# GNN phase: neighbour-score broadcast moved to split float32r matmuls, with the b2 row and small constants re-housed to make room

A Trainium2 kernel in raw Bass, reviewed for correctness before it was run.

## The reference

~~~python
import numpy as np
import jax
import jax.numpy as jnp
def _softmax(x, axis=-1):
    return jax.nn.softmax(x, axis=axis)
def _gelu(x):
    return jax.nn.gelu(x, approximate=True)
def _silu(x):
    return jax.nn.silu(x)
def _sigmoid(x):
    return jax.nn.sigmoid(x)
def _layernorm(x, axis=-1, eps=1e-05):
    m = jnp.mean(x, axis=axis, keepdims=True)
    v = jnp.var(x, axis=axis, keepdims=True)
    return (x - m) / jnp.sqrt(v + eps)
def _scatter_add(tgt, idx, src, axis=0):
    return tgt.at[idx].add(src)
def _segment_sum(src, seg, n):
    return jax.ops.segment_sum(src, seg, n)
kernel_name = 'mk_adj_ffn_d2_adj_r2_1b211c'
def setup_inputs(seed: int=0):
    np.random.seed(seed)
    _w = jnp.asarray
    def _rec_inputs():
        import jax
        import jax.numpy as jnp
        _gk = jax.random.key(seed)
        x = 7.22e-05 + 1 * jax.random.normal(jax.random.fold_in(_gk, 1), (32, 256, 256), jnp.float32)
        _w = (1.0 + jnp.arange(256, dtype=jnp.float32)) ** (-0.5)
        _w = _w / _w.mean()
        _pij = jnp.clip(0.0625 * _w[:, None] * _w[None, :], 0.0, 1.0)
        _a = jax.random.uniform(jax.random.fold_in(_gk, 2), (32, 256, 256)) < _pij
        adj = _a.astype(jnp.int32)
        return (x, adj)
    x, adj = _rec_inputs()
    def _L0_gnn_setup():
        import jax, jax.numpy as jnp
        import numpy as np
        EMBED_DIM = 256
        N_HEADS = 8
        HEAD_DIM = EMBED_DIM // N_HEADS
        NEG_INF = -1000000000.0
        key = jax.random.key(seed)
        ks = jax.random.split(key, 10)
        bs, n_agents = (64, 128)
        inputs = jax.random.normal(ks[0], (bs, n_agents, EMBED_DIM), dtype=jnp.float32)
        adj = jax.random.randint(ks[1], (bs, n_agents, n_agents), 0, 2, dtype=jnp.int32)
        s = 1.0 / np.sqrt(EMBED_DIM)
        Wq = jax.random.normal(ks[2], (EMBED_DIM, EMBED_DIM), dtype=jnp.float32) * s
        Wk = jax.random.normal(ks[3], (EMBED_DIM, EMBED_DIM), dtype=jnp.float32) * s
        Wv = jax.random.normal(ks[4], (EMBED_DIM, EMBED_DIM), dtype=jnp.float32) * s
        Wo = jax.random.normal(ks[5], (EMBED_DIM, EMBED_DIM), dtype=jnp.float32) * s
        bq = jnp.zeros((EMBED_DIM,), jnp.float32)
        bk = jnp.zeros((EMBED_DIM,), jnp.float32)
        bv = jnp.zeros((EMBED_DIM,), jnp.float32)
        bo = jnp.zeros((EMBED_DIM,), jnp.float32)
        return {'inputs': inputs, 'adj': adj, 'Wq': Wq, 'bq': bq, 'Wk': Wk, 'bk': bk, 'Wv': Wv, 'bv': bv, 'Wo': Wo, 'bo': bo}
    _L0_gnn_all = _L0_gnn_setup()
    _L0_gnn_in = {k: v for k, v in _L0_gnn_all.items() if k in ('Wq', 'bq', 'Wk', 'bk', 'Wv', 'bv', 'Wo', 'bo')}
    del _L0_gnn_all
    def _L0_ffn_setup():
        import jax, jax.numpy as jnp
        import numpy as np
        INPUT_SIZE = 256
        HIDDEN_SIZE = 256
        key = jax.random.key(seed)
        ks = jax.random.split(key, 9)
        B, T, I, H = (64, 256, INPUT_SIZE, HIDDEN_SIZE)
        scale = 1.0 / np.sqrt(I + H)
        x = jax.random.normal(ks[0], (B, T, I), dtype=jnp.float32)
        def lin(kw, kb):
            W = jax.random.uniform(kw, (I + H, H), minval=-scale, maxval=scale, dtype=jnp.float32)
            b = jax.random.uniform(kb, (H,), minval=-scale, maxval=scale, dtype=jnp.float32)
            return (W, b)
        W_f, b_f = lin(ks[1], ks[2])
        W_i, b_i = lin(ks[3], ks[4])
        W_c, b_c = lin(ks[5], ks[6])
        W_o, b_o = lin(ks[7], ks[8])
        return {'x': x, 'W_f': W_f, 'b_f': b_f, 'W_i': W_i, 'b_i': b_i, 'W_c': W_c, 'b_c': b_c, 'W_o': W_o, 'b_o': b_o}
    _L0_ffn_all = _L0_ffn_setup()
    _L0_ffn_in = {k: v for k, v in _L0_ffn_all.items() if k in ('W_f', 'b_f', 'W_i', 'b_i', 'W_c', 'b_c', 'W_o', 'b_o')}
    del _L0_ffn_all
    def _L1_gnn_setup():
        import jax, jax.numpy as jnp
        import numpy as np
        L = 3
        D = 256
        B, N = (8, 512)
        EPS = 1e-05
        def layernorm(x, gamma, beta):
            mu = jnp.mean(x, axis=-1, keepdims=True)
            var = jnp.var(x, axis=-1, keepdims=True)
            return (x - mu) * jax.lax.rsqrt(var + EPS) * gamma + beta
        key = jax.random.key(seed)
        ks = jax.random.split(key, 12)
        s = 1.0 / np.sqrt(D)
        node_features = jax.random.normal(ks[0], (B, N, D), dtype=jnp.float32)
        adjacency_matrix = jax.random.randint(ks[1], (B, N, N), 0, 2, dtype=jnp.int32)
        return {'node_features': node_features, 'adjacency_matrix': adjacency_matrix, 'attn_w': jax.random.normal(ks[2], (L, 2 * D), dtype=jnp.float32) * (1.0 / np.sqrt(2 * D)), 'attn_b': jax.random.normal(ks[3], (L,), dtype=jnp.float32) * 0.01, 'W1': jax.random.normal(ks[4], (L, D, 4 * D), dtype=jnp.float32) * s, 'b1': jnp.zeros((L, 4 * D), dtype=jnp.float32), 'W2': jax.random.normal(ks[5], (L, 4 * D, D), dtype=jnp.float32) * (1.0 / np.sqrt(4 * D)), 'b2': jnp.zeros((L, D), dtype=jnp.float32), 'g1': jnp.ones((L, D), dtype=jnp.float32), 'beta1': jnp.zeros((L, D), dtype=jnp.float32), 'g2': jnp.ones((L, D), dtype=jnp.float32), 'beta2': jnp.zeros((L, D), dtype=jnp.float32)}
    _L1_gnn_all = _L1_gnn_setup()
    _L1_gnn_in = {k: v for k, v in _L1_gnn_all.items() if k in ('attn_w', 'attn_b', 'W1', 'b1', 'W2', 'b2', 'g1', 'beta1', 'g2', 'beta2')}
    del _L1_gnn_all
    def _L1_ffn_setup():
        import jax, jax.numpy as jnp
        import numpy as np
        FP8_MAX = 448.0
        K, N = (256, 256)
        key = jax.random.key(seed)
        kx, kw = jax.random.split(key)
        x = jax.random.normal(kx, (8, 4096, K), dtype=jnp.float32)
        weight = jax.random.normal(kw, (K, N), dtype=jnp.float32) * 0.02
        return {'x': x, 'weight': weight}
    _L1_ffn_all = _L1_ffn_setup()
    _L1_ffn_in = {k: v for k, v in _L1_ffn_all.items() if k in ('weight',)}
    del _L1_ffn_all
    return {'x': x, 'adj': adj, 'L0_gnn_Wq': _L0_gnn_in['Wq'], 'L0_gnn_bq': _L0_gnn_in['bq'], 'L0_gnn_Wk': _L0_gnn_in['Wk'], 'L0_gnn_bk': _L0_gnn_in['bk'], 'L0_gnn_Wv': _L0_gnn_in['Wv'], 'L0_gnn_bv': _L0_gnn_in['bv'], 'L0_gnn_Wo': _L0_gnn_in['Wo'], 'L0_gnn_bo': _L0_gnn_in['bo'], 'L0_ffn_W_f': _L0_ffn_in['W_f'], 'L0_ffn_b_f': _L0_ffn_in['b_f'], 'L0_ffn_W_i': _L0_ffn_in['W_i'], 'L0_ffn_b_i': _L0_ffn_in['b_i'], 'L0_ffn_W_c': _L0_ffn_in['W_c'], 'L0_ffn_b_c': _L0_ffn_in['b_c'], 'L0_ffn_W_o': _L0_ffn_in['W_o'], 'L0_ffn_b_o': _L0_ffn_in['b_o'], 'L1_gnn_attn_w': _L1_gnn_in['attn_w'], 'L1_gnn_attn_b': _L1_gnn_in['attn_b'], 'L1_gnn_W1': _L1_gnn_in['W1'], 'L1_gnn_b1': _L1_gnn_in['b1'], 'L1_gnn_W2': _L1_gnn_in['W2'], 'L1_gnn_b2': _L1_gnn_in['b2'], 'L1_gnn_g1': _L1_gnn_in['g1'], 'L1_gnn_beta1': _L1_gnn_in['beta1'], 'L1_gnn_g2': _L1_gnn_in['g2'], 'L1_gnn_beta2': _L1_gnn_in['beta2'], 'L1_ffn_weight': _L1_ffn_in['weight']}
def reference(x, adj, L0_gnn_Wq, L0_gnn_bq, L0_gnn_Wk, L0_gnn_bk, L0_gnn_Wv, L0_gnn_bv, L0_gnn_Wo, L0_gnn_bo, L0_ffn_W_f, L0_ffn_b_f, L0_ffn_W_i, L0_ffn_b_i, L0_ffn_W_c, L0_ffn_b_c, L0_ffn_W_o, L0_ffn_b_o, L1_gnn_attn_w, L1_gnn_attn_b, L1_gnn_W1, L1_gnn_b1, L1_gnn_W2, L1_gnn_b2, L1_gnn_g1, L1_gnn_beta1, L1_gnn_g2, L1_gnn_beta2, L1_ffn_weight):
    import jax
    import jax.numpy as jnp
    def _L0_gnn_ref(inputs, adj, Wq, bq, Wk, bk, Wv, bv, Wo, bo):
        import jax, jax.numpy as jnp
        import numpy as np
        EMBED_DIM = 256
        N_HEADS = 8
        HEAD_DIM = EMBED_DIM // N_HEADS
        NEG_INF = -1000000000.0
        bs, n, _ = inputs.shape
        q = (inputs @ Wq + bq).reshape(bs, n, N_HEADS, HEAD_DIM)
        k = (inputs @ Wk + bk).reshape(bs, n, N_HEADS, HEAD_DIM)
        v = (inputs @ Wv + bv).reshape(bs, n, N_HEADS, HEAD_DIM)
        logits = jnp.einsum('bqhd,bkhd->bhqk', q, k) / np.sqrt(HEAD_DIM)
        mask = (adj > 0)[:, None, :, :]
        logits = jnp.where(mask, logits, NEG_INF)
        attn = jax.nn.softmax(logits, axis=-1)
        out = jnp.einsum('bhqk,bkhd->bqhd', attn, v).reshape(bs, n, EMBED_DIM)
        out = out @ Wo + bo
        return jax.nn.relu(out)
    def _L0_ffn_ref(x, W_f, b_f, W_i, b_i, W_c, b_c, W_o, b_o):
        import jax, jax.numpy as jnp
        import numpy as np
        INPUT_SIZE = 256
        HIDDEN_SIZE = 256
        B, T, I = x.shape
        H = W_f.shape[1]
        h0 = jnp.zeros((B, H), dtype=x.dtype)
        c0 = jnp.zeros((B, H), dtype=x.dtype)
        def step(carry, x_t):
            h_prev, c_prev = carry
            combined = jnp.concatenate((x_t, h_prev), axis=1)
            f_t = jax.nn.sigmoid(combined @ W_f + b_f)
            i_t = jax.nn.sigmoid(combined @ W_i + b_i)
            c_tilde = jnp.tanh(combined @ W_c + b_c)
            c_t = f_t * c_prev + i_t * c_tilde
            o_t = jax.nn.sigmoid(combined @ W_o + b_o)
            h_t = o_t * jnp.tanh(c_t)
            return ((h_t, c_t), h_t)
        _, hs = jax.lax.scan(step, (h0, c0), jnp.swapaxes(x, 0, 1))
        return jnp.swapaxes(hs, 0, 1)
    def _L1_gnn_ref(node_features, adjacency_matrix, attn_w, attn_b, W1, b1, W2, b2, g1, beta1, g2, beta2):
        import jax, jax.numpy as jnp
        import numpy as np
        L = 3
        D = 256
        B, N = (8, 512)
        EPS = 1e-05
        def layernorm(x, gamma, beta):
            mu = jnp.mean(x, axis=-1, keepdims=True)
            var = jnp.var(x, axis=-1, keepdims=True)
            return (x - mu) * jax.lax.rsqrt(var + EPS) * gamma + beta
        n = adjacency_matrix.shape[-1]
        mask = adjacency_matrix.astype(jnp.float32) + jnp.eye(n, dtype=jnp.float32) > 0
        x = node_features
        d = x.shape[-1]
        for l in range(attn_w.shape[0]):
            si = x @ attn_w[l, :d]
            sj = x @ attn_w[l, d:]
            scores = si[:, :, None] + sj[:, None, :] + attn_b[l]
            scores = jnp.where(scores >= 0, scores, 0.2 * scores)
            scores = jnp.where(mask, scores, -jnp.inf)
            attn = jax.nn.softmax(scores, axis=-1)
            agg = jnp.einsum('bij,bjd->bid', attn, x)
            h = layernorm(x + agg, g1[l], beta1[l])
            ff = jax.nn.gelu(h @ W1[l] + b1[l], approximate=False) @ W2[l] + b2[l]
            x = layernorm(h + ff, g2[l], beta2[l])
        return x
    def _L1_ffn_ref(x, weight):
        import jax, jax.numpy as jnp
        import numpy as np
        FP8_MAX = 448.0
        K, N = (256, 256)
        B, S, _ = x.shape
        x2d = x.reshape(-1, K)
        x_amax = jnp.max(jnp.abs(x2d))
        x_scale = FP8_MAX / jnp.maximum(x_amax, 1e-12)
        x_fp8 = jnp.clip(x2d * x_scale, -FP8_MAX, FP8_MAX).astype(jnp.float8_e4m3fn)
        w_amax = jnp.max(jnp.abs(weight))
        w_scale = FP8_MAX / jnp.maximum(w_amax, 1e-12)
        w_fp8 = jnp.clip(weight.T * w_scale, -FP8_MAX, FP8_MAX).astype(jnp.float8_e4m3fn)
        res = jnp.matmul(x_fp8.astype(jnp.float32), w_fp8.astype(jnp.float32).T)
        out = res * (1.0 / x_scale * (1.0 / w_scale))
        return out.reshape(B, S, N).astype(x.dtype)
    x = x + _L0_gnn_ref(_layernorm(x, axis=-1), adj, L0_gnn_Wq, L0_gnn_bq, L0_gnn_Wk, L0_gnn_bk, L0_gnn_Wv, L0_gnn_bv, L0_gnn_Wo, L0_gnn_bo)
    x = x + _L0_ffn_ref(_layernorm(x, axis=-1), L0_ffn_W_f, L0_ffn_b_f, L0_ffn_W_i, L0_ffn_b_i, L0_ffn_W_c, L0_ffn_b_c, L0_ffn_W_o, L0_ffn_b_o)
    x = x + _L1_gnn_ref(_layernorm(x, axis=-1), adj, L1_gnn_attn_w, L1_gnn_attn_b, L1_gnn_W1, L1_gnn_b1, L1_gnn_W2, L1_gnn_b2, L1_gnn_g1, L1_gnn_beta1, L1_gnn_g2, L1_gnn_beta2)
    x = x + _L1_ffn_ref(_layernorm(x, axis=-1), L1_ffn_weight)
    return x
_drawn_inputs = setup_inputs
def setup_inputs(seed=0):
    import zlib
    import numpy as np
    out = dict(_drawn_inputs(seed))
    spreads = {'L0_gnn_bq': (0.0, 0.355),
     'L0_gnn_bk': (0.0, 2.0),
     'L0_gnn_bv': (0.0, 0.1),
     'L0_gnn_bo': (0.0, 0.1),
     'L1_gnn_b1': (0.0, 0.1),
     'L1_gnn_b2': (0.0, 0.1),
     'L1_gnn_g1': (1.0, 0.2),
     'L1_gnn_beta1': (0.0, 0.1),
     'L1_gnn_g2': (1.0, 0.2),
     'L1_gnn_beta2': (0.0, 0.1)}
    factors = {'L0_ffn_W_f': 5.04,
     'L0_ffn_b_f': 58.8,
     'L0_ffn_W_i': 3.014,
     'L0_ffn_b_i': 51.448,
     'L0_ffn_W_o': 3.03,
     'L0_ffn_b_o': 47.338,
     'L1_gnn_attn_b': 64.0}
    for name, (base, spread) in spreads.items():
        noise = np.random.default_rng([zlib.crc32(name.encode()), seed]).standard_normal(out[name].shape)
        drawn = base * np.exp(spread * noise) if base else spread * noise
        out[name] = jnp.asarray(drawn.astype(out[name].dtype))
    for name, factor in factors.items():
        out[name] = (out[name] * factor).astype(out[name].dtype)
    return out
~~~

## The kernel before

This version passed the check below.

Parts that the change does not touch are left out, as marked.

~~~python
from contextlib import ExitStack
import numpy as np
import concourse.bass as bass
from concourse import mybir
F32 = mybir.dt.float32
BF16 = mybir.dt.bfloat16
I32 = mybir.dt.int32
ALU = mybir.AluOpType
ACT = mybir.ActivationFunctionType
AX = mybir.AxisListType
P = 128
B, N, D = 32, 256, 256
NT = N // P
KC = D // P
H, HD = 8, 32
HG = P // HD
L = 3
FF = 4 * D
MC = FF // P
EPS = 1e-5
MASKED = -1e30
GATES = 4
Q = 4
HQ = D // Q
SEG = 8
# ... lines 26 to 33 left out
def constants(nc, t):
    with ExitStack() as ctx:
        cleared = ctx.enter_context(nc.semaphore("cleared"))
        made = ctx.enter_context(nc.semaphore("made"))
        with nc.Block() as block:
            @block.gpsimd
            def _(pool):
                pool.memset(t.ident[:, :], 0.0).then_inc(cleared, 1)
                pool.memset(t.ones[:, :], 1.0)
                pool.memset(t.power[:, :], -0.5)
# ... lines 44 to 51 left out
def attention_phase(nc, t, a):
    with ExitStack() as ctx:
        def sb(name, shape, dt=F32):
            return ctx.enter_context(nc.sbuf_tensor("a_" + name, shape, dt))
        def ps(name):
            return ctx.enter_context(nc.psum_tensor("a_" + name, [P, 512], F32))
        def sem(name):
            return ctx.enter_context(nc.semaphore("a_" + name))
# ... lines 60 to 94 left out
        with nc.Block() as block:
# ... lines 96 to 113 left out
            def _(pool):
                def rsqrt1(b):
                    pool.wait_ge(mv1_done, b + 1)
                    pool.tensor_tensor(veps1[:, :, 0], mv1[:, :, 1], t.eps[:, :], ALU.add).then_inc(veps1_done, 1)
                    pool.wait_ge(veps1_done, b + 1)
                    pool.tensor_tensor(rstd1[:, :, 0], veps1[:, :, 0], t.power[:, :], ALU.pow).then_inc(rstd1_done, 1)
                def rsqrt2(b):
                    pool.wait_ge(mv2_done, b + 1)
                    pool.tensor_tensor(veps2[:, :, 0], mv2[:, :, 1], t.eps[:, :], ALU.add).then_inc(veps2_done, 1)
                    pool.wait_ge(veps2_done, b + 1)
                    pool.tensor_tensor(rstd2[:, :, 0], veps2[:, :, 0], t.power[:, :], ALU.pow).then_inc(rstd2_done, 1)
                rsqrt1(0)
                rsqrt1(1)
# ... lines 127 to 179 left out
            def _(dve):
# ... lines 181 to 190 left out
                def masks(b):
                    after(dve, scores_ps, b * H)
                    dve.tensor_scalar(mask[:, :], adj[:, :, :].rearrange("p t n -> p (t n)"), 0.0, MASKED,
                                      ALU.is_le, ALU.mult).then_inc(mask_done, 1)
                def moments1(b):
                    alone(dve, x_in, b * 16 + 16, passed)
# ... lines 197 to 215 left out
                def largest(b, h):
                    dve.wait_ge(scores_ps, b * H + h + 1)
                    dve.tensor_reduce(nmax[:, h, :], score_bank[h % 2][:, :].rearrange("p (t k) -> p t k", t=NT), AX.X,
                                      ALU.max, negate=True).then_inc(max_done, 1)
                def odd_out(b, h):
                    dve.wait_ge(turned_ps, b * H + h + 1)
                    after(dve, heads_ps, b * 2 + h // HG)
                    dve.tensor_copy(probsT[h % HG][:, :, :], turn_bank[1][:, :]).then_inc(odd_done, 1)
                def heads_out(b, g):
# ... lines 225 to 227 left out
                    dve.wait_ge(rden_done, b * 2 + g + 1)
                    dve.tensor_tensor(outT[:, g, :], head_bank[:, 0:N], rden[:, :], ALU.mult).then_inc(heads_done, 1)
                def residual(b):
                    dve.wait_ge(proj_ps, b + 1)
# ... lines 232 to 236 left out
                    dve.scalar_tensor_tensor(out=t.x[:, b, :, :], in0=gated[:, :, :], scalar=0.0, in1=t.x[:, b, :, :],
                                             op0=ALU.max, op1=ALU.add).then_inc(x_done, 1)
                def moments2(b):
                    alone(dve, x_done, b + 1, passed)
# ... lines 241 to 291 left out
                dve.wait_ge(rows_in, 4 * 16)
                dve.tensor_scalar(bqs_col[:, :], bq_col[:, :], HD ** -0.5, None, ALU.mult).then_inc(bqs_done, 1)
                graph(0, False, True)
                with dve.Fori(1, B - 1) as b:
# ... lines 296 to 302 left out
            def _(pe):
# ... lines 304 to 313 left out
                def turn_xn2(b):
                    pe.wait_ge(xn2_done, b + 1)
                    pe.wait_ge(even_done, (H // 2) * (min(b + 2, B) if isinstance(b, int) else b + 2))
                    turn(turn_bank[0], xn2).then_inc(xn2T_ps, 1)
                def queries(b, m):
# ... lines 319 to 434 left out
def lstm_phase(nc, t, a, hidden):
    with ExitStack() as ctx:
        def sb(name, shape, dt=F32):
            return ctx.enter_context(nc.sbuf_tensor("l_" + name, shape, dt))
        def sem(name):
            return ctx.enter_context(nc.semaphore("l_" + name))
# ... lines 441 to 448 left out
        gate_bank, o_bank = ([ctx.enter_context(nc.psum_tensor(f"l_{n}{i}", [P, 512], F32)) for i in range(2)] for n in "GO")
        CELL = 3
# ... lines 451 to 457 left out
        STEPS = 2 * SEG
        names = ("f", "i", "c", "o")
        n_weights = 16 * (GATES + GATES * KC * Q + GATES * Q)
        with nc.Block() as block:
            @block.sync
            def _(sp):
                for g, n in enumerate(names):
# ... lines 465 to 467 left out
                    for j in range(Q):
                        part = slice(j * B, (j + 1) * B)
                        for c in range(KC):
                            sp.dma_start(wh[part, c, g, :], rows[j, c]).then_inc(weights_in, 16)
                        sp.dma_start(bias[part, g, :], b[j * HQ:(j + 1) * HQ].partition_broadcast(B)).then_inc(weights_in, 16)
                with sp.Fori(0, N // STEPS) as s:
                    for half in range(2):
# ... lines 475 to 487 left out
            def _(pe):
                def step(n, u):
# ... lines 490 to 505 left out
                    for bank, gates, done in parts:
                        multiply(bank, gates, hT, wh, True).then_inc(done, 1)
                pe.sem_inc(xt_free, 2)
                pe.wait_ge(weights_in, n_weights)
# ... lines 510 to 527 left out
            def _(dve):
                def step(s, u):
# ... lines 530 to 533 left out
                    dve.wait_ge(cand_done, n + 1)
                    dve.tensor_tensor(fresh[:, :], fi[:, 1, :], cand[:, :], ALU.mult).then_inc(fresh_done, 1)
                    dve.wait_ge(fresh_done, n + 1)
                    dve.tensor_tensor(cell[:, :], kept[:, :], fresh[:, :], ALU.add).then_inc(cell_done, 1)
                    if u % SEG == 0:
                        dve.wait_ge(stored[half], s * Q * 16)
                    dve.wait_ge(og_done, n + 1)
                    dve.wait_ge(tanh_done, n + 1)
                    dve.tensor_tensor(hs[half][:, u % SEG, :], og[:, :], tanh_c[:, :], ALU.mult).then_inc(h_done, 1)
                    dve.wait_ge(h_done, n + 1)
                    dve.transpose(hT[:, :, :], hs[half][:, u % SEG, :]).then_inc(hT_done, 1)
# ... lines 545 to 547 left out
                    for u in range(STEPS):
                        step(s, u)
def gnn_phase(nc, t, a, hidden):
    with ExitStack() as ctx:
        def sb(name, shape, dt=F32):
            return ctx.enter_context(nc.sbuf_tensor("g_" + name, shape, dt))
        def ps(name):
            return ctx.enter_context(nc.psum_tensor("g_" + name, [P, 512], F32))
        def sem(name):
            return ctx.enter_context(nc.semaphore("g_" + name))
        small, used = sb("small", [P, 96]), []
        def tiny(*shape):
            n, at = int(np.prod(shape)), sum(used)
            used.append(n)
            part = small[:, at:at + n]
            return part if len(shape) == 1 else part.rearrange("p (t w) -> p t w", w=shape[1])
        w1, w2 = sb("w1", [P, KC, FF]), sb("w2", [P, MC, D])
        aw, aw_first = sb("aw", [P, 2, D]), sb("aw_first", [P, 2, D])
        g1_row, beta1_row, b2_row, g2_row, beta2_row = (
            sb(n, [P, D]) for n in ("g1_row", "beta1_row", "b2_row", "g2_row", "beta2_row"))
        g1_col, beta1_col, b1_col, ab_cols = tiny(KC), tiny(KC), tiny(MC), tiny(L)
        warm = tiny(NT)
        diag = sb("diag", [P, NT, P])
        own, top, lead = tiny(NT), tiny(NT), tiny(NT)
        most, shift, shift2 = tiny(NT), tiny(NT), tiny(NT)
        probs = sb("probs", [P, NT, N])
        total, rtotal = tiny(NT), tiny(NT)
        probsT = sb("probsT", [P, NT, N])
        r1, h, hT = sb("r1", [P, NT, D]), sb("h", [P, NT, D]), sb("hT", [P, KC, N])
        steep = r1
        product, entered_junk = r1, probs
        hs = probsT
        act1 = sb("act1", [P, MC, N])
        r2 = sb("r2", [P, NT, D])
        stats1, mv1, veps1, rstd1 = (tiny(NT, w) for w in (6, 2, 1, 1))
        stats3, mv3, veps3, rstd3 = (tiny(NT, w) for w in (6, 2, 1, 1))
        stats2, mv2, veps2, rstd2 = (tiny(NT, w) for w in (6, 2, 1, 1))
        score_bank, turn_bank, agg_bank, ff_bank = ps("S"), ps("T"), ps("A"), ps("F")
        hidden_bank = [ps(f"H{q}") for q in range(MC // 2)]
        NB = MC // 2
        att_in, net_in, finish_in = sem("att_in"), sem("net_in"), sem("finish_in")
        ATT_IN, NET_IN, FINISH_IN = 5 * 16, 2 * 16, 2 * 16
        w1_in, aw_in, aw_first_in, hs_in = sem("w1_in"), sem("aw_in"), sem("aw_first_in"), sem("hs_in")
        (entered_x, entered_stats, entered_mv, entered_veps, entered_rstd, entered_nodes, entered_product,
         entered_pair) = (sem("entered_" + n) for n in ("x", "stats", "mv", "veps", "rstd", "nodes", "product", "pair"))
        left_x, left_stats, left_mv, left_veps, left_rstd, left_nodes, left_most = (
            sem("left_" + n) for n in ("x", "stats", "mv", "veps", "rstd", "nodes", "most"))
        pair_done, nodes_done = sem("pair_done"), sem("nodes_done")
        (diag_done, scores_ps, own_done, top_done, lead_done, most_done, shift_done, exp_done, probs_done,
         rtotal_done, turned_ps, turned_done, agg_ps, r1_done, stats1_done, mv1_done, veps1_done, rstd1_done,
         norm1_done, hg_done, h_done, hT_ps, hT_done, hidden_ps, gelu_done, ff_ps, r2_done, stats2_done,
         mv2_done, veps2_done, rstd2_done, norm2_done, scaled_done, product_done) = (sem(n) for n in (
            "diag_done", "scores_ps", "own_done", "top_done", "lead_done", "most_done", "shift_done", "exp_done",
            "probs_done", "rtotal_done", "turned_ps", "turned_done", "agg_ps", "r1_done", "stats1_done", "mv1_done",
            "veps1_done", "rstd1_done", "norm1_done", "hg_done", "h_done", "hT_ps", "hT_done",
            "hidden_ps", "gelu_done", "ff_ps", "r2_done", "stats2_done", "mv2_done", "veps2_done", "rstd2_done",
            "norm2_done", "scaled_done", "product_done"))
        rows_done, warm_done = sem("rows_done"), sem("warm_done")
        def walk(eng, start, body, end):
            start((0, 0))
            body((0, 1), (0, 0), None, 2)
            with eng.Fori(1, B - 2) as b:
                body((0, b + 1), (0, b), (0, b - 1), b + 2)
            body((0, B - 1), (0, B - 2), (0, B - 3), None)
            for l in range(1, L):
                body((l, 0), (l - 1, B - 1), (l - 1, B - 2), None)
                body((l, 1), (l, 0), (l - 1, B - 1), None)
                with eng.Fori(1, B - 1) as b:
                    body((l, b + 1), (l, b), (l, b - 1), None)
            body(None, (L - 1, B - 1), (L - 1, B - 2), None)
            end((L - 1, B - 1))
        passed = sem("passed")
        with nc.Block() as block:
            @block.sync
            def _(sp):
                def load_hidden(e):
                    sp.dma_start(hs[:, :, :], hidden[e].rearrange("(t p) d -> p t d", p=P)).then_inc(hs_in, 16)
                load_hidden(0)
                sp.dma_start(aw_first[:, :, :], a["L1_gnn_attn_w"][0].rearrange("(s d) -> s d", s=2).partition_broadcast(P)
                             ).then_inc(aw_first_in, 16)
                sp.dma_start(ab_cols[:, :], a["L1_gnn_attn_b"].partition_broadcast(P)).then_inc(aw_first_in, 16)
                for l in range(L):
                    after(sp, hidden_ps, l * B * NB)
                    sp.dma_start(w1[:, :, :], a["L1_gnn_W1"][l].rearrange("(c p) n -> p c n", p=P)).then_inc(w1_in, 16)
                    after(sp, h_done, l * B)
                    after(sp, hT_done, l * B)
                    row = lambda name, dst, done: sp.dma_start(dst[:, :], a[name][l].partition_broadcast(P)).then_inc(done, 16)
                    row("L1_gnn_g1", g1_row, att_in)
                    row("L1_gnn_beta1", beta1_row, att_in)
                    row("L1_gnn_b2", b2_row, att_in)
                    with nc.allow_non_contiguous_dma(reason="columns"):
                        sp.dma_start(g1_col[:, :], a["L1_gnn_g1"][l].rearrange("(c p) -> p c", p=P)).then_inc(att_in, 16)
                        sp.dma_start(beta1_col[:, :], a["L1_gnn_beta1"][l].rearrange("(c p) -> p c", p=P)).then_inc(att_in, 16)
                    after(sp, ff_ps, l * B)
                    sp.dma_start(w2[:, :, :], a["L1_gnn_W2"][l].rearrange("(c p) n -> p c n", p=P)).then_inc(net_in, 16)
                    with nc.allow_non_contiguous_dma(reason="columns"):
                        sp.dma_start(b1_col[:, :], a["L1_gnn_b1"][l].rearrange("(c p) -> p c", p=P)).then_inc(net_in, 16)
                    after(sp, nodes_done, l * B)
                    row("L1_gnn_g2", g2_row, finish_in)
                    row("L1_gnn_beta2", beta2_row, finish_in)
                    if l < L - 1:
                        after(sp, pair_done, l * B)
                        sp.dma_start(aw[:, :, :], a["L1_gnn_attn_w"][l + 1].rearrange("(s d) -> s d", s=2
                                     ).partition_broadcast(P)).then_inc(aw_in, 16)
                    if l == 0:
                        sp.wait_ge(entered_x, 1)
                        load_hidden(1)
                        with sp.Fori(2, B) as e:
                            sp.wait_ge(agg_ps, e - 1)
                            load_hidden(e)
            @block.gpsimd
            def _(pool):
                def rsqrt1(l, b):
                    n = l * B + b
                    pool.wait_ge(mv1_done, n + 1)
                    pool.tensor_tensor(veps1[:, :, 0], mv1[:, :, 1], t.eps[:, :], ALU.add).then_inc(veps1_done, 1)
                    pool.wait_ge(veps1_done, n + 1)
                    pool.tensor_tensor(rstd1[:, :, 0], veps1[:, :, 0], t.power[:, :], ALU.pow).then_inc(rstd1_done, 1)
                def residual(l, b):
                    n = l * B + b
                    if isinstance(b, int) and b == 0:
                        pool.wait_ge(att_in, (l + 1) * ATT_IN)
                        pool.tensor_tensor(beta1_row[:, :], beta1_row[:, :], b2_row[:, :], ALU.add).then_inc(rows_done, 1)
                    pool.wait_ge(norm1_done, n + 1)
                    after(pool, r2_done, n)
                    for it in range(NT):
                        last = pool.tensor_tensor(h[:, it, :], r1[:, it, :], g1_row[:, :], ALU.mult)
                    last.then_inc(hg_done, 1)
                def residual_end(l, b):
                    n = l * B + b
                    pool.wait_ge(hg_done, n + 1)
                    pool.wait_ge(rows_done, l + 1)
                    for it in range(NT):
                        last = pool.tensor_tensor(h[:, it, :], h[:, it, :], beta1_row[:, :], ALU.add)
                    last.then_inc(h_done, 1)
                def rsqrt2(l, b):
                    n = l * B + b
                    pool.wait_ge(mv2_done, n + 1)
                    pool.tensor_tensor(veps2[:, :, 0], mv2[:, :, 1], t.eps[:, :], ALU.add).then_inc(veps2_done, 1)
                    pool.wait_ge(veps2_done, n + 1)
                    pool.tensor_tensor(rstd2[:, :, 0], veps2[:, :, 0], t.power[:, :], ALU.pow).then_inc(rstd2_done, 1)
                def scale(l, b):
                    n = l * B + b
                    pool.wait_ge(norm2_done, n + 1)
                    pool.wait_ge(finish_in, (l + 1) * FINISH_IN)
                    for it in range(NT):
                        last = pool.tensor_tensor(r2[:, it, :], r2[:, it, :], g2_row[:, :], ALU.mult)
                    last.then_inc(scaled_done, 1)
                def move(l, b):
# ... lines 697 to 701 left out
                def enter(e):
                    pool.wait_ge(hs_in, e * 16 + 16)
                    pool.tensor_tensor(t.x[:, e, :, :], t.x[:, e, :, :], hs[:, :, :], ALU.add).then_inc(entered_x, 1)
                def rsqrt_entered(e):
                    pool.wait_ge(entered_mv, e + 1)
                    pool.tensor_tensor(veps3[:, :, 0], mv3[:, :, 1], t.eps[:, :], ALU.add).then_inc(entered_veps, 1)
                    pool.wait_ge(entered_veps, e + 1)
                    pool.tensor_tensor(rstd3[:, :, 0], veps3[:, :, 0], t.power[:, :], ALU.pow).then_inc(entered_rstd, 1)
                def leave(b):
                    pool.wait_ge(nodes_done, (L - 1) * B + b + 1)
                    pool.tensor_tensor(t.x[:, b, :, :], t.x[:, b, :, :], t.nodes[:, b, :, :], ALU.add).then_inc(left_x, 1)
                def rsqrt_left(b):
                    pool.wait_ge(left_mv, b + 1)
                    pool.tensor_tensor(veps3[:, :, 0], mv3[:, :, 1], t.eps[:, :], ALU.add).then_inc(left_veps, 1)
                    pool.wait_ge(left_veps, b + 1)
                    pool.tensor_tensor(rstd3[:, :, 0], veps3[:, :, 0], t.power[:, :], ALU.pow).then_inc(left_rstd, 1)
                def start(at):
                    for e in range(2):
# ... lines 720 to 749 left out
            def _(act):
                def attend(l, b):
                    n = l * B + b
                    after(act, warm_done, n)
                    act.activation(warm[:, :], t.eps[:, :], ACT.Exp).then_inc(warm_done, 1)
                    act.wait_ge(shift_done, n + 1)
                    after(act, turned_ps, n)
                    after(act, hT_ps, n)
                    after(act, hg_done, n)
                    for it in range(NT):
                        act.activation(probs[:, it, :], score_bank[:, it * N:(it + 1) * N], ACT.Exp, bias=shift[:, it:it + 1])
                        last = act.activation(steep[:, it, :], score_bank[:, it * N:(it + 1) * N], ACT.Exp,
                                              bias=shift2[:, it:it + 1], scale=0.2)
                    last.then_inc(exp_done, 1)
# ... lines 764 to 769 left out
                        for i in range(2):
                            last = act.activation(act1[:, 2 * q + i, :], hidden_bank[q][:, i * N:(i + 1) * N], ACT.Gelu,
                                                  bias=b1_col[:, 2 * q + i:2 * q + i + 1])
                        last.then_inc(gelu_done, 1)
                def body(ahead, now, behind, entering):
                    if ahead:
                        attend(*ahead)
                    feed(*now)
                walk(act, lambda at: attend(*at), body, lambda at: None)
            @block.vector
            def _(dve):
                def as_neighbour(l, b):
                    n = l * B + b
                    pair = t.pair[:, b, :, :]
                    if l == 0:
                        dve.wait_ge(entered_pair, b + 1)
                    else:
                        dve.wait_ge(pair_done, n - B + 1)
                    after(dve, scores_ps, n)
                    for it in range(NT):
                        last = dve.tensor_scalar(diag[:, it, :], t.ident[:, :], pair[:, it, 1:2], None, ALU.mult)
                    last.then_inc(diag_done, 1)
                def largest(l, b):
                    n = l * B + b
                    dve.tensor_scalar(own[:, :], t.pair[:, b, :, 0], ab_cols[:, l:l + 1], None, ALU.add).then_inc(own_done, 1)
                    dve.wait_ge(scores_ps, n + 1)
                    dve.tensor_reduce(top[:, :], score_bank[:, :].rearrange("p (t k) -> p t k", t=NT), AX.X,
                                      ALU.max).then_inc(top_done, 1)
                    dve.wait_ge(top_done, n + 1)
                    dve.wait_ge(own_done, n + 1)
                    dve.tensor_tensor(lead[:, :], top[:, :], own[:, :], ALU.add).then_inc(lead_done, 1)
                    dve.wait_ge(lead_done, n + 1)
                    dve.scalar_tensor_tensor(out=most[:, :], in0=lead[:, :], scalar=0.2, in1=lead[:, :], op0=ALU.mult,
                                             op1=ALU.max).then_inc(most_done, 1)
                    dve.wait_ge(most_done, n + 1)
                    after(dve, exp_done, n)
                    dve.tensor_tensor(shift[:, :], own[:, :], most[:, :], ALU.subtract)
                    dve.scalar_tensor_tensor(out=shift2[:, :], in0=own[:, :], scalar=0.2, in1=most[:, :], op0=ALU.mult,
                                             op1=ALU.subtract).then_inc(shift_done, 1)
                def larger(l, b):
                    n = l * B + b
                    dve.wait_ge(exp_done, n + 1)
                    for it in range(NT):
                        last = dve.scalar_tensor_tensor(out=probs[:, it, :], in0=probs[:, it, :], scalar=1.0,
                                                        in1=steep[:, it, :], op0=ALU.mult, op1=ALU.max,
                                                        accum_out=total[:, it:it + 1])
                    last.then_inc(probs_done, 1)
                    dve.wait_ge(probs_done, n + 1)
                    dve.reciprocal(rtotal[:, :], total[:, :]).then_inc(rtotal_done, 1)
                def turned(l, b):
# ... lines 820 to 822 left out
                    if l == 0:
                        dve.wait_ge(entered_x, min(b + 2, B) if isinstance(b, int) else b + 2)
                    dve.tensor_copy(probsT[:, :, :], turn_bank[:, :]).then_inc(turned_done, 1)
                def norm1(l, b, meanwhile):
# ... lines 827 to 850 left out
                    dve.wait_ge(hT_ps, n + 1)
                    dve.wait_ge(att_in, (l + 1) * ATT_IN)
                    after(dve, hidden_ps, n * NB)
                    for c in range(KC):
# ... lines 855 to 857 left out
                def feed(l, b):
# ... lines 859 to 862 left out
                    dve.tensor_tensor(r2[:, :, :], ff_bank[:, :].rearrange("p (t d) -> p t d", t=NT), h[:, :, :],
                                      ALU.add).then_inc(r2_done, 1)
                    alone(dve, r2_done, n + 1, passed)
                    for it in range(NT):
# ... lines 867 to 888 left out
                def next_pair(l, b):
                    n = l * B + b
                    dve.wait_ge(nodes_done, n + 1)
                    dve.wait_ge(aw_in, (l + 1) * 16)
                    dve.wait_ge(entered_pair, b + 1) if l == 0 else dve.wait_ge(pair_done, n - B + 1)
                    pairs(b, aw, product, product_done, pair_done, n)
                def moments_entered(e):
# ... lines 896 to 922 left out
                def norm_left(b):
# ... lines 924 to 929 left out
                    dve.tensor_reduce(t.mosts[:, bass.ds(b, 1)], t.nodes[:, b, :, :], AX.XY, ALU.max,
                                      apply_absolute_value=True).then_inc(left_most, 1)
                def start(at):
                    dve.wait_ge(aw_first_in, 2 * 16)
# ... lines 934 to 942 left out
                def body(ahead, now, behind, entering):
# ... lines 944 to 964 left out
                    def meanwhile():
                        if entering is not None:
                            pair_entered(entering)
                        if leaving:
                            norm_left(behind[1])
                    if ahead:
                        norm1(*ahead, meanwhile)
                    else:
                        meanwhile()
                def end(at):
                    feed(*at)
                    norm2(*at)
                    moments_left(at[1])
                    norm_left(at[1])
                walk(dve, start, body, end)
            @block.tensor
            def _(pe):
                def scores(l, b):
                    n = l * B + b
                    pe.wait_ge(diag_done, n + 1)
                    after(pe, exp_done, n)
                    pe.matmul(score_bank[:, :], t.identb[:, :], t.gmask[:, b, :], start=True, stop=False,
                              skip_group_check=True)
                    for it in range(NT):
                        for jt in range(NT):
                            last = pe.matmul(score_bank[:, it * N + jt * P:it * N + (jt + 1) * P], t.ones[:, :].broadcast_to((P, P)),
                                             diag[:, jt, :], start=False, stop=True, skip_group_check=True)
                    last.then_inc(scores_ps, 1)
                def turn_probs(l, b):
                    n = l * B + b
                    pe.wait_ge(probs_done, n + 1)
                    after(pe, hT_done, n)
                    for jt in range(NT):
                        for it in range(NT):
                            last = pe.transpose(turn_bank[:, jt * N + it * P:jt * N + (it + 1) * P],
                                                probs[:, it, jt * P:(jt + 1) * P], t.ident[:, :])
                    last.then_inc(turned_ps, 1)
                def aggregate(l, b):
                    n = l * B + b
                    pe.wait_ge(turned_done, n + 1)
                    after(pe, r1_done, n)
                    for it in range(NT):
                        for jt in range(NT):
                            last = pe.matmul(agg_bank[:, it * D:(it + 1) * D], probsT[:, jt, it * P:(it + 1) * P],
                                             t.nodes[:, b, jt, :], start=(jt == 0), stop=(jt == NT - 1))
                    last.then_inc(agg_ps, 1)
                def turn_h(l, b):
# ... lines 1012 to 1066 left out
def last_phase(nc, t, a, out):
    STEP = float(2 ** 20)
    LEAST = 1.5 * 2 ** 14
    EXPONENT, HALF = 0x7F800000, 0x00400000
    U32 = mybir.dt.uint32
    with ExitStack() as ctx:
        def sb(name, shape, dt=F32):
            return ctx.enter_context(nc.sbuf_tensor("q_" + name, shape, dt))
        def sem(name):
            return ctx.enter_context(nc.semaphore("q_" + name))
# ... lines 1077 to 1084 left out
        turn_bank = [ctx.enter_context(nc.psum_tensor(f"q_T{i}", [P, 1024], BF16)) for i in range(2)]
        out_bank = [ctx.enter_context(nc.psum_tensor(f"q_O{i}", [P, 512], F32)) for i in range(2)]
# ... lines 1087 to 1091 left out
        G = B // 2
        with nc.Block() as block:
# ... lines 1094 to 1103 left out
            def _(pool):
                pool.wait_ge(most_done, 2)
                pool.partition_all_reduce(tops[:, :], most[:, :], P, bass.bass_isa.ReduceOp.max).then_inc(tops_done, 1)
                with pool.Fori(0, G) as g:
                    for i in range(2):
                        pool.wait_ge(sum_done[i], g + 1)
                        pool.wait_ge(turned_ps[i], g)
                        pool.tensor_tensor(xq[i][:, :, :], total[i][:, :, :], step_of[i][:, :, :], ALU.subtract).then_inc(xq_done[i], 1)
            @block.scalar
            def _(act):
# ... lines 1114 to 1138 left out
            def _(dve):
                dve.tensor_reduce(most[:, 0:1], t.mosts[:, :], AX.X, ALU.max).then_inc(most_done, 1)
                dve.wait_ge(weight_in, 16)
                dve.tensor_reduce(most[:, 1:2], weight[:, :, :], AX.XY, ALU.max, apply_absolute_value=True).then_inc(most_done, 1)
                dve.wait_ge(tops_done, 1)
                dve.tensor_scalar(floor[:, :], tops[:, :], 1e-12, None, ALU.max).then_inc(math_done, 1)
                dve.wait_ge(math_done, 1)
                dve.reciprocal(inv[:, :], floor[:, :]).then_inc(math_done, 1)
                dve.wait_ge(math_done, 2)
                dve.tensor_scalar(scale[:, :], inv[:, :], FP8_MAX, None, ALU.mult).then_inc(math_done, 1)
                dve.wait_ge(math_done, 3)
                dve.reciprocal(rscale[:, :], scale[:, :]).then_inc(math_done, 1)
                dve.wait_ge(math_done, 4)
                dve.tensor_tensor(oscale[:, 0:1], rscale[:, 0:1], rscale[:, 1:2], ALU.mult).then_inc(math_done, 1)
                dve.wait_ge(math_done, 5)
                dve.tensor_scalar(weight[:, :, :], weight[:, :, :], scale[:, 1:2], FP8_MAX, ALU.mult, ALU.min).then_inc(wchain, 1)
                dve.wait_ge(wchain, 1)
                dve.tensor_scalar(weight[:, :, :], weight[:, :, :], -FP8_MAX, None, ALU.max).then_inc(wchain, 1)
                dve.wait_ge(wchain, 2)
                dve.tensor_scalar(wstep[:, :, :].bitcast(U32), weight[:, :, :].bitcast(U32), EXPONENT, HALF,
                                  ALU.bitwise_and, ALU.bitwise_or).then_inc(wchain, 1)
                dve.wait_ge(wchain, 3)
                dve.tensor_scalar(wstep[:, :, :], wstep[:, :, :], STEP, LEAST, ALU.mult, ALU.max).then_inc(wchain, 1)
                dve.wait_ge(wchain, 4)
                dve.tensor_tensor(wsum[:, :, :], weight[:, :, :], wstep[:, :, :], ALU.add).then_inc(wchain, 1)
                dve.wait_ge(wchain, 5)
                dve.tensor_tensor(wq[:, :, :], wsum[:, :, :], wstep[:, :, :], ALU.subtract).then_inc(wq_done, 1)
                def quantise(g, i):
                    b = g * 2 + i
                    dve.wait_ge(xq_done[i], g)
                    dve.tensor_scalar(val[i][:, :, :], t.nodes[:, b, :, :], scale[:, 0:1], FP8_MAX, ALU.mult,
                                      ALU.min).then_inc(val_done[i], 1)
                    dve.wait_ge(val_done[i], g + 1)
                    dve.tensor_scalar(step_of[i][:, :, :].bitcast(U32), val[i][:, :, :].bitcast(U32), EXPONENT, HALF,
# ... lines 1173 to 1177 left out
                    dve.scalar_tensor_tensor(out=total[i][:, :, :], in0=val[i][:, :, :], scalar=-FP8_MAX,
                                             in1=step_of[i][:, :, :], op0=ALU.max, op1=ALU.add).then_inc(sum_done[i], 1)
                def result(g, i):
                    dve.wait_ge(out_ps[i], g + 1)
                    dve.wait_ge(stored[i], g * 16)
                    dve.scalar_tensor_tensor(out=res[i][:, :, :], in0=out_bank[i][:, :].rearrange("p (t d) -> p t d", t=NT),
                                             scalar=oscale[:, 0:1], in1=t.x[:, g * 2 + i, :, :], op0=ALU.mult,
                                             op1=ALU.add).then_inc(res_done[i], 1)
                for i in range(2):
                    quantise(0, i)
                with dve.Fori(1, G) as g:
                    for i in range(2):
                        quantise(g, i)
                        result(g - 1, i)
                for i in range(2):
                    result(G - 1, i)
class Shared:
    pass
def build_program(nc, a, out):
    hidden = nc.dram_tensor("hidden", (B, N, D), F32, kind="Internal").ap()
    t = Shared()
    with ExitStack() as ctx:
        def sb(name, shape, dt=F32):
            return ctx.enter_context(nc.sbuf_tensor(name, shape, dt))
        t.x = sb("x", [P, B, NT, D])
        t.seq = sb("seq", [P, KC, N, B])
        t.nodes = t.seq[:, :, :, :].rearrange("p c n b -> p (c n b)").rearrange("p (g t d) -> p g t d", g=B, t=NT)
        t.pair = sb("pair", [P, B, NT, 2])
        t.mosts = sb("mosts", [P, B])
        t.gmask = sb("gmask", [P, B, NT * N], BF16)
        t.ident, t.identb, t.ones = sb("ident", [P, P]), sb("identb", [P, P], BF16), sb("ones", [P, 1])
        t.eps, t.power = sb("eps", [P, NT]), sb("power", [P, NT])
        constants(nc, t)
        attention_phase(nc, t, a)
        lstm_phase(nc, t, a, hidden)
        gnn_phase(nc, t, a, hidden)
        last_phase(nc, t, a, out)
_INS = ['x', 'adj', 'L0_gnn_Wq', 'L0_gnn_bq', 'L0_gnn_Wk', 'L0_gnn_bk', 'L0_gnn_Wv', 'L0_gnn_bv', 'L0_gnn_Wo',
        'L0_gnn_bo', 'L0_ffn_W_f', 'L0_ffn_b_f', 'L0_ffn_W_i', 'L0_ffn_b_i', 'L0_ffn_W_c', 'L0_ffn_b_c',
        'L0_ffn_W_o', 'L0_ffn_b_o', 'L1_gnn_attn_w', 'L1_gnn_attn_b', 'L1_gnn_W1', 'L1_gnn_b1', 'L1_gnn_W2',
        'L1_gnn_b2', 'L1_gnn_g1', 'L1_gnn_beta1', 'L1_gnn_g2', 'L1_gnn_beta2', 'L1_ffn_weight']
def kernel(**inputs):
    import numpy as _np
    import concourse.bacc as _bacc
    from concourse import mybir as _mybir
    from concourse.bass_utils import run_bass_kernel_spmd as _run
    nc = _bacc.Bacc("TRN2", target_bir_lowering=False, num_devices=1)
    arrays, args = {}, {}
    for name in _INS:
        x = _np.ascontiguousarray(inputs[name])
        arrays[f"in_{name}_dram"] = x
        args[name] = nc.dram_tensor(f"in_{name}_dram", x.shape, _mybir.dt.from_np(x.dtype), kind="ExternalInput").ap()
    out = nc.dram_tensor("out_0_dram", (B, N, D), F32, kind="ExternalOutput").ap()
# ... lines 1231 to 1234 left out
~~~

## The change

The neighbour term of the attention scores was spread over the partitions by fp32 matmuls of ones against a diagonal. This version splits each neighbour value into a float32r upper part and a float32r remainder, builds one diagonal for each, and accumulates both on top of the mask with float32r matmuls 256 columns wide, so nearly full fp32 accuracy is kept in cheaper passes. The larger `diag` is paid for by dropping `b2_row`. The b2 row now lands in `h[:, 0, :]` for layer 0 and in the spent `aw_first[:, 0, :]` for later layers, and `eps` and `power` share one tensor.

~~~diff
--- before.py
+++ after.py
@@ -2,8 +2,9 @@
 import numpy as np
 import concourse.bass as bass
 from concourse import mybir
 F32 = mybir.dt.float32
+F32R = mybir.dt.float32r
 BF16 = mybir.dt.bfloat16
 I32 = mybir.dt.int32
 ALU = mybir.AluOpType
 ACT = mybir.ActivationFunctionType
@@ -562,20 +563,22 @@
             part = small[:, at:at + n]
             return part if len(shape) == 1 else part.rearrange("p (t w) -> p t w", w=shape[1])
         w1, w2 = sb("w1", [P, KC, FF]), sb("w2", [P, MC, D])
         aw, aw_first = sb("aw", [P, 2, D]), sb("aw_first", [P, 2, D])
-        g1_row, beta1_row, b2_row, g2_row, beta2_row = (
-            sb(n, [P, D]) for n in ("g1_row", "beta1_row", "b2_row", "g2_row", "beta2_row"))
+        g1_row, beta1_row, g2_row, beta2_row = (sb(n, [P, D]) for n in ("g1_row", "beta1_row", "g2_row", "beta2_row"))
         g1_col, beta1_col, b1_col, ab_cols = tiny(KC), tiny(KC), tiny(MC), tiny(L)
         warm = tiny(NT)
-        diag = sb("diag", [P, NT, P])
+        parts = sb("parts", [P, 2, NT], F32R)
+        upper, lower = parts[:, 0, :], parts[:, 1, :]
+        diag = sb("diag", [P, 2, NT, P], F32R)
         own, top, lead = tiny(NT), tiny(NT), tiny(NT)
         most, shift, shift2 = tiny(NT), tiny(NT), tiny(NT)
         probs = sb("probs", [P, NT, N])
         total, rtotal = tiny(NT), tiny(NT)
         probsT = sb("probsT", [P, NT, N])
         r1, h, hT = sb("r1", [P, NT, D]), sb("h", [P, NT, D]), sb("hT", [P, KC, N])
         steep = r1
+        b2_rows = [h[:, 0, :]] + [aw_first[:, 0, :]] * (L - 1)
         product, entered_junk = r1, probs
         hs = probsT
         act1 = sb("act1", [P, MC, N])
         r2 = sb("r2", [P, NT, D])
@@ -601,8 +604,9 @@
             "probs_done", "rtotal_done", "turned_ps", "turned_done", "agg_ps", "r1_done", "stats1_done", "mv1_done",
             "veps1_done", "rstd1_done", "norm1_done", "hg_done", "h_done", "hT_ps", "hT_done",
             "hidden_ps", "gelu_done", "ff_ps", "r2_done", "stats2_done", "mv2_done", "veps2_done", "rstd2_done",
             "norm2_done", "scaled_done", "product_done"))
+        parts_done = sem("parts_done")
         rows_done, warm_done = sem("rows_done"), sem("warm_done")
         def walk(eng, start, body, end):
             start((0, 0))
             body((0, 1), (0, 0), None, 2)
@@ -633,9 +637,10 @@
                     after(sp, hT_done, l * B)
                     row = lambda name, dst, done: sp.dma_start(dst[:, :], a[name][l].partition_broadcast(P)).then_inc(done, 16)
                     row("L1_gnn_g1", g1_row, att_in)
                     row("L1_gnn_beta1", beta1_row, att_in)
-                    row("L1_gnn_b2", b2_row, att_in)
+                    after(sp, entered_pair, min(l, 1) * B)
+                    row("L1_gnn_b2", b2_rows[l], att_in)
                     with nc.allow_non_contiguous_dma(reason="columns"):
                         sp.dma_start(g1_col[:, :], a["L1_gnn_g1"][l].rearrange("(c p) -> p c", p=P)).then_inc(att_in, 16)
                         sp.dma_start(beta1_col[:, :], a["L1_gnn_beta1"][l].rearrange("(c p) -> p c", p=P)).then_inc(att_in, 16)
                     after(sp, ff_ps, l * B)
@@ -666,9 +671,9 @@
                 def residual(l, b):
                     n = l * B + b
                     if isinstance(b, int) and b == 0:
                         pool.wait_ge(att_in, (l + 1) * ATT_IN)
-                        pool.tensor_tensor(beta1_row[:, :], beta1_row[:, :], b2_row[:, :], ALU.add).then_inc(rows_done, 1)
+                        pool.tensor_tensor(beta1_row[:, :], beta1_row[:, :], b2_rows[l], ALU.add).then_inc(rows_done, 1)
                     pool.wait_ge(norm1_done, n + 1)
                     after(pool, r2_done, n)
                     for it in range(NT):
                         last = pool.tensor_tensor(h[:, it, :], r1[:, it, :], g1_row[:, :], ALU.mult)
@@ -784,11 +789,18 @@
                     if l == 0:
                         dve.wait_ge(entered_pair, b + 1)
                     else:
                         dve.wait_ge(pair_done, n - B + 1)
+                    after(dve, parts_done, 2 * n)
+                    dve.tensor_copy(upper[:, :], pair[:, :, 1]).then_inc(parts_done, 1)
+                    dve.wait_ge(parts_done, 2 * n + 1)
+                    dve.tensor_tensor(lower[:, :], pair[:, :, 1], upper[:, :].bitcast(F32), ALU.subtract).then_inc(parts_done, 1)
                     after(dve, scores_ps, n)
-                    for it in range(NT):
-                        last = dve.tensor_scalar(diag[:, it, :], t.ident[:, :], pair[:, it, 1:2], None, ALU.mult)
+                    dve.wait_ge(parts_done, 2 * n + 2)
+                    for k, part in enumerate((upper, lower)):
+                        for it in range(NT):
+                            last = dve.tensor_scalar(diag[:, k, it, :], t.ident[:, :], part[:, it:it + 1].bitcast(F32),
+                                                     None, ALU.mult)
                     last.then_inc(diag_done, 1)
                 def largest(l, b):
                     n = l * B + b
                     dve.tensor_scalar(own[:, :], t.pair[:, b, :, 0], ab_cols[:, l:l + 1], None, ALU.add).then_inc(own_done, 1)
@@ -984,12 +996,12 @@
                     pe.wait_ge(diag_done, n + 1)
                     after(pe, exp_done, n)
                     pe.matmul(score_bank[:, :], t.identb[:, :], t.gmask[:, b, :], start=True, stop=False,
                               skip_group_check=True)
-                    for it in range(NT):
-                        for jt in range(NT):
-                            last = pe.matmul(score_bank[:, it * N + jt * P:it * N + (jt + 1) * P], t.ones[:, :].broadcast_to((P, P)),
-                                             diag[:, jt, :], start=False, stop=True, skip_group_check=True)
+                    for k in range(2):
+                        for it in range(NT):
+                            last = pe.matmul(score_bank[:, it * N:(it + 1) * N], t.ones_r[:, :].broadcast_to((P, P)),
+                                             diag[:, k, :, :], start=False, stop=True, skip_group_check=True)
                     last.then_inc(scores_ps, 1)
                 def turn_probs(l, b):
                     n = l * B + b
                     pe.wait_ge(probs_done, n + 1)
@@ -1204,10 +1216,12 @@
         t.nodes = t.seq[:, :, :, :].rearrange("p c n b -> p (c n b)").rearrange("p (g t d) -> p g t d", g=B, t=NT)
         t.pair = sb("pair", [P, B, NT, 2])
         t.mosts = sb("mosts", [P, B])
         t.gmask = sb("gmask", [P, B, NT * N], BF16)
-        t.ident, t.identb, t.ones = sb("ident", [P, P]), sb("identb", [P, P], BF16), sb("ones", [P, 1])
-        t.eps, t.power = sb("eps", [P, NT]), sb("power", [P, NT])
+        t.ident, t.identb, t.ones_r = sb("ident", [P, P]), sb("identb", [P, P], BF16), sb("ones_r", [P, 1], F32R)
+        t.ones = t.ones_r[:, :].bitcast(F32)
+        small = sb("eps_power", [P, 2, NT])
+        t.eps, t.power = small[:, 0, :], small[:, 1, :]
         constants(nc, t)
         attention_phase(nc, t, a)
         lstm_phase(nc, t, a, hidden)
         gnn_phase(nc, t, a, hidden)
~~~

## The check

The check is the build for the chip, then a run in the instruction-level simulator with its race detector on. The run must end, and the outputs must be finite and agree with the reference within bounds. The ways it can end:

A. it passes
B. a data race: two accesses to the same memory (SBUF, PSUM or DRAM) that nothing orders, a PSUM bank conflict among them
C. a semaphore race: a wait that different increments can meet, or an increment or clear that is not ordered with a wait and can change what the wait sees
D. deadlock or hang: instructions wait on each other for ever, whether the build finds the cycle, the simulator stops, or the run times out
E. NaN or inf turns up in an output or on the way
F. wrong values: finite, but they differ from the reference by more than the check allows
G. a read of memory that was never written or still holds another tile's data, or an access out of bounds
H. the build refuses the kernel: no space, an operand or instruction that the hardware rules do not allow, or a check of the builder such as low-precision accumulation
I. the chip stops the program with an error

## The review, before the run

**Score layout.** The old code wrote columns `it*N + jt*P`. The new matmul writes `score_bank[:, it * N:(it + 1) * N]` from `diag[:, k, :, :]`, whose flattened column is `jt*P + j`, so the order is the same. Each output is 256 columns inside one 512-column bank. The bf16 mask matmul still opens the bank with `start=True`. All four float32r matmuls use `start=False`, so k=0 and k=1 both add. An early `stop=True` does nothing on the chip (Trainium skill, PSUM page), and `skip_group_check=True` is kept.

**parts.** Trip n increments `parts_done` twice, and the waits are 2n, 2n+1 and 2n+2. The total is 192 over 96 trips.
- The upper-to-lower read is ordered by 2n+1, and the diagonal's scalar reads by 2n+2.
- Rewriting `upper` and `lower` in the next trip is safe. `largest` waited for `scores_ps` n+1, PE got there only after `diag_done` n+1, and that increment sits on the last of the four diagonal writes.

**diag.** DVE rewrites it behind `after(dve, scores_ps, n)`, and PE reads it behind `diag_done`. Both are safe.

**b2, layer 0.** The DMA fills `h[:, 0, :]`, and the pool waits for `att_in` 80 (five DMAs of 16). It then adds into `beta1_row`, and only later writes `h` in the same `residual`. That write-after-read is on one engine with no wait on `rows_done` between. Each Q7 core reads and then writes its own 16 partitions in program order, so the order holds. `residual_end` waits for `rows_done` before it uses the sum. No visible line touches `h` earlier.

**b2, layers 1 and 2.** `aw_first` serves the entering pairs. `after(sp, entered_pair, min(l, 1) * B)` waits for all 32, which also covers the first `aw_first` load. SP has already waited for `hidden_ps` and `h_done` of the previous layer, so this adds no cycle. Layer 2's overwrite follows `h_done` 64, behind the pool's layer 1 read. `ATT_IN` stays at five DMAs.

**Space.** Dropping `b2_row` frees 1024 bytes per partition and `diag` takes 1024 more. `parts` adds 16 bytes and joining `eps` with `power` gives back any padding. Persistent tensors are about 165.3 kB and this phase about 47.5 kB, against about 208 KiB. It is tight, but essentially unchanged.

**Views.** `t.eps`, `t.power` and `t.ones` become access patterns, and the shown uses (`t.eps[:, :]`, `t.ones[:, :]`) still index them. `pair[:, :, 1]` with a loop index matches the existing `t.pair[:, b, :, 0]`. `2 * n` has a precedent in `(H // 2) * (b + 2)`.

**Numerics.** If writing float32r rounds, the remainder is taken from the rounded value (`upper[:, :].bitcast(F32)`), so the two parts restore nearly the whole fp32 number. If the write does not round, `lower` is zero and accuracy rests on the matmul's own treatment. Ones are exact. The masked -1e30 entries stay finite.

**Least trusted.** This is the kernel's first use of float32r. `diag` and `parts` are written with float32r outputs. `t.ones_r` is filled by `pool.memset(t.ones[:, :], 1.0)` through an fp32 view and then read as float32r with a step-0 `broadcast_to`. A builder rule that every float32r operand be rounded by its producer, or a float32r operand-pattern rule, would refuse it here. No line shown states such a rule, and the value 1.0 needs no rounding. Second is the pool's unguarded write-after-read on `h`, should the detector demand a semaphore even within one engine.

A 60%, B 8%, C 2%, D 2%, E 1%, F 4%, G 1%, H 21%, I 1%.

Forecast: A

## The result

The version failed with a data race.

~~~text
RaceCondition: Single-core race (core 0)
WRITE(g_h) without proper synchronization with prior op READ(g_h) which is Pool instruction #405, but this WRITE is only synchronized with Pool instructions through #403.
Prior Instruction I-2454 :  PL TensorTensor wait:S[g_att_in]>=80 out=[dt.float32@g_beta1_row_set:[[256, 128], [1, 256]]] in=[dt.float32@g_beta1_row_set:[[256, 128], [1, 256]], dt.float32@g_h_set:[[512, 128], [1, 256]]] op=AluOpType.add  update:S[g_rows_done]++1
Current Instruction I-2456 :  PL TensorTensor wait:S[g_norm1_done]>=1 out=[dt.float32@g_h_set:[[512, 128], [1, 256]]] in=[dt.float32@g_r1_set:[[512, 128], [1, 256]], dt.float32@g_g1_row_set:[[256, 128], [1, 256]]] op=AluOpType.mult 
~~~

## The repair

A later version passed the same check. Against the failing version:

~~~diff
--- before.py
+++ after.py
@@ -667,27 +667,27 @@
                     pool.wait_ge(mv1_done, n + 1)
                     pool.tensor_tensor(veps1[:, :, 0], mv1[:, :, 1], t.eps[:, :], ALU.add).then_inc(veps1_done, 1)
                     pool.wait_ge(veps1_done, n + 1)
                     pool.tensor_tensor(rstd1[:, :, 0], veps1[:, :, 0], t.power[:, :], ALU.pow).then_inc(rstd1_done, 1)
                 def residual(l, b):
                     n = l * B + b
                     if isinstance(b, int) and b == 0:
                         pool.wait_ge(att_in, (l + 1) * ATT_IN)
                         pool.tensor_tensor(beta1_row[:, :], beta1_row[:, :], b2_rows[l], ALU.add).then_inc(rows_done, 1)
+                        pool.wait_ge(rows_done, l + 1)
                     pool.wait_ge(norm1_done, n + 1)
                     after(pool, r2_done, n)
                     for it in range(NT):
                         last = pool.tensor_tensor(h[:, it, :], r1[:, it, :], g1_row[:, :], ALU.mult)
                     last.then_inc(hg_done, 1)
                 def residual_end(l, b):
                     n = l * B + b
                     pool.wait_ge(hg_done, n + 1)
-                    pool.wait_ge(rows_done, l + 1)
                     for it in range(NT):
                         last = pool.tensor_tensor(h[:, it, :], h[:, it, :], beta1_row[:, :], ALU.add)
                     last.then_inc(h_done, 1)
                 def rsqrt2(l, b):
                     n = l * B + b
                     pool.wait_ge(mv2_done, n + 1)
                     pool.tensor_tensor(veps2[:, :, 0], mv2[:, :, 1], t.eps[:, :], ALU.add).then_inc(veps2_done, 1)
                     pool.wait_ge(veps2_done, n + 1)
                     pool.tensor_tensor(rstd2[:, :, 0], veps2[:, :, 0], t.power[:, :], ALU.pow).then_inc(rstd2_done, 1)
~~~

## Which parts matter

Each of these was run through the same check:

- only the part of the repair at lines 676 to 676 (from `pool.wait_ge(norm1_done, n + 1)`) of the failing version: passed the check
- only the part of the repair at lines 684 to 684 (from `pool.wait_ge(rows_done, l + 1)`) of the failing version: failed with a data race, as before

## Why

The fault lies in putting the layer 0 b2 row into a buffer that the pool itself overwrites a few instructions later. The change sets `b2_rows = [h[:, 0, :]] + [aw_first[:, 0, :]] * (L - 1)`, so in layer 0 the addition in `residual` reads `h[:, 0, :]`:

`pool.tensor_tensor(beta1_row[:, :], beta1_row[:, :], b2_rows[l], ALU.add).then_inc(rows_done, 1)`

The next work in the same function is `pool.wait_ge(norm1_done, n + 1)`, then `after(pool, r2_done, n)`, then the loop that writes `h[:, it, :]`. For `it` = 0 that write covers the bytes the addition reads.

The only signal before the multiply that the addition has finished is `rows_done`. No wait on it stands between the read and the write. The one wait on it in the code shown, `pool.wait_ge(rows_done, l + 1)`, is in `residual_end`, after the multiplies. It was placed for the later read of `beta1_row`, which was enough while b2 had its own `b2_row` that the pool never wrote.

The numbers in the message place it. The prior instruction waits for `S[g_att_in]>=80`, which is (0 + 1) × 5 × 16, so l = 0. The current one waits for `S[g_norm1_done]>=1`, so n = 0. It reads `g_r1_set` and `g_g1_row_set` and writes `g_h_set` with op mult, which is the first multiply of `residual(0, 0)`.

By the message, the write is synchronised with the pool's own instructions through #403, while the addition is #405. The wait on `norm1_done` probably carries that knowledge. The detector does not accept issue order within the pool as proof that #405 has finished reading. Which instruction #403 is cannot be read off, since the pool's body and most of `norm1` are left out. The pow of `rsqrt1` is a plausible guess.

Layers 1 and 2 do not have this conflict. Their b2 row is in `aw_first`, which no pool line shown writes.

The repair adds `pool.wait_ge(rows_done, l + 1)` directly after the addition, inside the `b == 0` branch. `rows_done` rises once per layer, so waits of 1, 2 and 3 match it exactly. The wait holds the pool until the addition has completed, so its read of `h` is over before the first multiply writes there. Run alone, this line passed the check. It orders the two accesses by a real completion, so it is a cure and does not merely quiet the detector.

The other half of the repair deletes the wait in `residual_end`. Run alone, it failed with a data race as before. With the new wait in place the deletion removes a redundancy: `residual(l, 0)` has already waited for `rows_done` before any `residual_end` of that layer.

The split into `upper` and `lower`, the float32r `diag`, the wider matmuls, `t.ones_r` and the joined `eps_power` take no part in the race, though the larger `diag` is why the row was moved. They remain unchanged in the version that passed. The evidence does not show whether moving the layer 0 row to a buffer the pool never writes would also pass (not run).

## On a chip

Harm is unlikely. The Trainium skill's GPSIMD Engine Reference says each Q7 core serves its own 16 partitions and starts the next Pool instruction only after finishing its share of the last, and here each partition of `h` is read and then written by the same core. The stale reads measured there involve partitions another core wrote, and nothing shown measures this write after a read on a chip.

## The review in hindsight

The review found the very pair of accesses but cleared it. The step that went wrong is "Each Q7 core reads and then writes its own 16 partitions in program order, so the order holds." That argues about the hardware, while the check was a race detector. The review assumed without checking that the detector honours issue order within an engine.

It came back to the point as "Second is the pool's unguarded write-after-read on `h`, should the detector demand a semaphore even within one engine." It then gave B 8% and forecast A. So it named the cause and chose another letter.

The code showed completion waits in use within one engine. `rsqrt1` puts `pool.wait_ge(veps1_done, n + 1)` between two adjacent pool instructions, there for a read after a write. The review itself looked for a completion behind a write after a read in `parts`, tracing the DVE's own rewrite of `upper` and `lower` through `scores_ps` and `diag_done`. Applied to `h`, the same trace finds no wait on `rows_done` before the multiply.

Its larger worry, that float32r operands would be refused, did not come true. The views, the `aw_first` reuse and the counts held in the repaired version.

## What to carry to other kernels

When a buffer is dropped and its contents are moved into another tensor, list every later write to the new home and find the wait that puts each one after the last read. An existing wait on the reader's semaphore may have been placed for a different hazard and come too late for the new one. In hand-synchronised code under this race detector, look for a completion wait between two Pool instructions when one writes bytes that the other touches, even when the second only overwrites what the first read: in this run issue order on the pool did not count.
